# Self-attention: the denominator-reciprocal DMAs move from the SP queue to the ACT queue, and the pipeline lags after DEN_MOVED are lengthened

A Trainium2 kernel in raw Bass, reviewed for correctness before it was run.

## The reference

~~~python
import numpy as np
import jax
import jax.numpy as jnp
def _softmax(x, axis=-1):
    return jax.nn.softmax(x, axis=axis)
def _gelu(x):
    return jax.nn.gelu(x, approximate=True)
def _silu(x):
    return jax.nn.silu(x)
def _sigmoid(x):
    return jax.nn.sigmoid(x)
def _layernorm(x, axis=-1, eps=1e-05):
    m = jnp.mean(x, axis=axis, keepdims=True)
    v = jnp.var(x, axis=axis, keepdims=True)
    return (x - m) / jnp.sqrt(v + eps)
def _scatter_add(tgt, idx, src, axis=0):
    return tgt.at[idx].add(src)
def _segment_sum(src, seg, n):
    return jax.ops.segment_sum(src, seg, n)
kernel_name = 'mk_decoder_postln_d1_seqx_r2_e2dfc6'
def setup_inputs(seed: int=0):
    np.random.seed(seed)
    _w = jnp.asarray
    def _rec_inputs():
        import jax
        import jax.numpy as jnp
        _rk = jax.random.key(seed)
        x = 7.22e-05 + 1 * jax.random.normal(jax.random.fold_in(_rk, 1), (2, 2048, 512), jnp.float32)
        _lenS = 2048 - jax.random.randint(jax.random.fold_in(_rk, 7), (2,), 0, max(1, 2048 // 4) + 1, jnp.int32)
        _lenS2 = 77 - jax.random.randint(jax.random.fold_in(_rk, 8), (2,), 0, max(1, 77 // 4) + 1, jnp.int32)
        _ctx_1024P = jax.random.normal(jax.random.fold_in(_rk, 11), (2, 16, 512), jnp.float32)
        _ctx_1024c = jax.random.dirichlet(jax.random.fold_in(_rk, 511), 0.3 * jnp.ones((16,), jnp.float32), (2, 77))
        _ctx_1024t = jnp.einsum('bsk,bkd->bsd', _ctx_1024c, _ctx_1024P)
        _ctx_1024t = _ctx_1024t * jax.lax.rsqrt(jnp.mean(jnp.square(_ctx_1024t)) + 1e-12) * 0.953939
        ctx_1024 = 4.13588e-05 + 0.999923 * (_ctx_1024t + 0.3 * jax.random.normal(jax.random.fold_in(_rk, 611), (2, 77, 512), jnp.float32))
        _validS = jnp.arange(2048)[None, :] < _lenS[:, None]
        _validS2 = jnp.arange(77)[None, :] < _lenS2[:, None]
        _causal = jnp.tril(jnp.ones((2048, 2048), dtype=bool))
        mask_Bx1x1xS2_ff0 = jnp.where(jnp.ones((2, 1, 1, 77), dtype=bool), 0.0, -1000000000.0).astype(jnp.float32)
        return (x, ctx_1024, mask_Bx1x1xS2_ff0)
    x, ctx_1024, mask_Bx1x1xS2_ff0 = _rec_inputs()
    def _L0_attn_setup():
        import jax, jax.numpy as jnp
        import numpy as np
        B, T, D, H = (2, 1024, 512, 16)
        key = jax.random.key(seed)
        k0, k1, k2, k3 = jax.random.split(key, 4)
        s = 0.02
        return {'x': jax.random.normal(k0, (B, T, D), dtype=jnp.float32), 'Wqkv': jax.random.normal(k1, (3 * D, D), dtype=jnp.float32) * s, 'Wout': jax.random.normal(k2, (D, D), dtype=jnp.float32) * s, 'bout': jax.random.normal(k3, (D,), dtype=jnp.float32) * s}
    _L0_attn_all = _L0_attn_setup()
    _L0_attn_in = {k: v for k, v in _L0_attn_all.items() if k in ('Wqkv', 'Wout', 'bout')}
    del _L0_attn_all
    def _L0_xattn_setup():
        import jax, jax.numpy as jnp
        import numpy as np
        D_MODEL = 512
        NUM_HEADS = 16
        HEAD_DIM = D_MODEL // NUM_HEADS
        NEG = -1000000000.0
        def _split_heads(x):
            B, S, _ = x.shape
            return x.reshape(B, S, NUM_HEADS, HEAD_DIM).transpose(0, 2, 1, 3)
        key = jax.random.key(seed)
        ks = jax.random.split(key, 12)
        B, S = (4, 1024)
        scale = 1.0 / np.sqrt(D_MODEL)
        return {'q': jax.random.normal(ks[0], (B, S, D_MODEL), jnp.float32), 'k': jax.random.normal(ks[1], (B, S, D_MODEL), jnp.float32), 'v': jax.random.normal(ks[2], (B, S, D_MODEL), jnp.float32), 'mask': jnp.zeros((B, 1, 1, S), jnp.float32), 'Wq': jax.random.normal(ks[3], (D_MODEL, D_MODEL), jnp.float32) * scale, 'bq': jnp.zeros((D_MODEL,), jnp.float32), 'Wk': jax.random.normal(ks[4], (D_MODEL, D_MODEL), jnp.float32) * scale, 'bk': jnp.zeros((D_MODEL,), jnp.float32), 'Wv': jax.random.normal(ks[5], (D_MODEL, D_MODEL), jnp.float32) * scale, 'bv': jnp.zeros((D_MODEL,), jnp.float32), 'Wo': jax.random.normal(ks[6], (D_MODEL, D_MODEL), jnp.float32) * scale, 'bo': jnp.zeros((D_MODEL,), jnp.float32)}
    _L0_xattn_all = _L0_xattn_setup()
    _L0_xattn_in = {k: v for k, v in _L0_xattn_all.items() if k in ('Wq', 'bq', 'Wk', 'bk', 'Wv', 'bv', 'Wo', 'bo')}
    del _L0_xattn_all
    def _L0_ffn_setup():
        import jax, jax.numpy as jnp
        import numpy as np
        D_MODEL = 512
        D_FF = 2048
        N_EXPERTS = 8
        D_EXPERT = D_FF // N_EXPERTS
        TOP_K = 2
        LB_WEIGHT = 0.01
        B, S = (4, 1024)
        def _top_k_softmax(logits, k):
            vals, _ = jax.lax.top_k(logits, k)
            thresh = vals[..., -1:]
            masked = jnp.where(logits >= thresh, logits, -jnp.inf)
            return jax.nn.softmax(masked, axis=-1)
        key = jax.random.key(seed)
        ks = jax.random.split(key, 8)
        x = jax.random.normal(ks[0], (B, S, D_MODEL), dtype=jnp.float32)
        w1 = jax.random.normal(ks[1], (N_EXPERTS, D_MODEL, D_EXPERT), dtype=jnp.float32) * (1.0 / np.sqrt(D_MODEL))
        b1 = jnp.zeros((N_EXPERTS, D_EXPERT), dtype=jnp.float32)
        w2 = jax.random.normal(ks[2], (N_EXPERTS, D_EXPERT, D_MODEL), dtype=jnp.float32) * (1.0 / np.sqrt(D_EXPERT))
        b2 = jnp.zeros((N_EXPERTS, D_MODEL), dtype=jnp.float32)
        centroids = jax.random.normal(ks[3], (N_EXPERTS, D_MODEL), dtype=jnp.float32) * 0.02
        w_route = jax.random.normal(ks[4], (N_EXPERTS, D_MODEL), dtype=jnp.float32) * (1.0 / np.sqrt(D_MODEL))
        return {'x': x, 'w1': w1, 'b1': b1, 'w2': w2, 'b2': b2, 'centroids': centroids, 'w_route': w_route}
    _L0_ffn_all = _L0_ffn_setup()
    _L0_ffn_in = {k: v for k, v in _L0_ffn_all.items() if k in ('w1', 'b1', 'w2', 'b2', 'centroids', 'w_route')}
    del _L0_ffn_all
    return {'x': x, 'ctx_1024': ctx_1024, 'mask_Bx1x1xS2_ff0': mask_Bx1x1xS2_ff0, 'L0_attn_Wqkv': _L0_attn_in['Wqkv'], 'L0_attn_Wout': _L0_attn_in['Wout'], 'L0_attn_bout': _L0_attn_in['bout'], 'L0_xattn_Wq': _L0_xattn_in['Wq'], 'L0_xattn_bq': _L0_xattn_in['bq'], 'L0_xattn_Wk': _L0_xattn_in['Wk'], 'L0_xattn_bk': _L0_xattn_in['bk'], 'L0_xattn_Wv': _L0_xattn_in['Wv'], 'L0_xattn_bv': _L0_xattn_in['bv'], 'L0_xattn_Wo': _L0_xattn_in['Wo'], 'L0_xattn_bo': _L0_xattn_in['bo'], 'L0_ffn_w1': _L0_ffn_in['w1'], 'L0_ffn_b1': _L0_ffn_in['b1'], 'L0_ffn_w2': _L0_ffn_in['w2'], 'L0_ffn_b2': _L0_ffn_in['b2'], 'L0_ffn_centroids': _L0_ffn_in['centroids'], 'L0_ffn_w_route': _L0_ffn_in['w_route']}
def reference(x, ctx_1024, mask_Bx1x1xS2_ff0, L0_attn_Wqkv, L0_attn_Wout, L0_attn_bout, L0_xattn_Wq, L0_xattn_bq, L0_xattn_Wk, L0_xattn_bk, L0_xattn_Wv, L0_xattn_bv, L0_xattn_Wo, L0_xattn_bo, L0_ffn_w1, L0_ffn_b1, L0_ffn_w2, L0_ffn_b2, L0_ffn_centroids, L0_ffn_w_route):
    import jax
    import jax.numpy as jnp
    def _L0_attn_ref(x, Wqkv, Wout, bout):
        import jax, jax.numpy as jnp
        import numpy as np
        B, T, D, H = (2, 1024, 512, 16)
        b, t, d = x.shape
        h = H
        dh = d // h
        qkv = x @ Wqkv.T
        q, k, v = jnp.split(qkv, 3, axis=-1)
        def merge_heads(z):
            return z.reshape(b, t, h, dh).transpose(0, 2, 1, 3)
        q, k, v = map(merge_heads, (q, k, v))
        scale = dh ** (-0.5)
        dots = jnp.einsum('bhid,bhjd->bhij', q, k) * scale
        causal_mask = jnp.triu(jnp.ones((t, t), dtype=bool), 1)
        dots = jnp.where(causal_mask, -jnp.inf, dots)
        attn = jax.nn.softmax(dots, axis=-1)
        out = jnp.einsum('bhij,bhjd->bhid', attn, v)
        out = out.transpose(0, 2, 1, 3).reshape(b, t, d)
        return out @ Wout.T + bout
    def _L0_xattn_ref(q, k, v, mask, Wq, bq, Wk, bk, Wv, bv, Wo, bo):
        import jax, jax.numpy as jnp
        import numpy as np
        D_MODEL = 512
        NUM_HEADS = 16
        HEAD_DIM = D_MODEL // NUM_HEADS
        NEG = -1000000000.0
        def _split_heads(x):
            B, S, _ = x.shape
            return x.reshape(B, S, NUM_HEADS, HEAD_DIM).transpose(0, 2, 1, 3)
        qh = _split_heads(q @ Wq + bq)
        kh = _split_heads(k @ Wk + bk)
        vh = _split_heads(v @ Wv + bv)
        scores = jnp.einsum('bhqd,bhkd->bhqk', qh, kh) / jnp.sqrt(jnp.asarray(HEAD_DIM, jnp.float32))
        attn = jax.nn.softmax(scores + mask * NEG, axis=-1)
        out = jnp.einsum('bhqk,bhkd->bhqd', attn, vh)
        B, H, Sq, Dh = out.shape
        out = out.transpose(0, 2, 1, 3).reshape(B, Sq, H * Dh)
        return out @ Wo + bo
    def _L0_ffn_ref(x, w1, b1, w2, b2, centroids, w_route):
        import jax, jax.numpy as jnp
        import numpy as np
        D_MODEL = 512
        D_FF = 2048
        N_EXPERTS = 8
        D_EXPERT = D_FF // N_EXPERTS
        TOP_K = 2
        LB_WEIGHT = 0.01
        B, S = (4, 1024)
        def _top_k_softmax(logits, k):
            vals, _ = jax.lax.top_k(logits, k)
            thresh = vals[..., -1:]
            masked = jnp.where(logits >= thresh, logits, -jnp.inf)
            return jax.nn.softmax(masked, axis=-1)
        eps = 1e-12
        x_norm = x / jnp.maximum(jnp.linalg.norm(x, axis=-1, keepdims=True), eps)
        c_norm = centroids / jnp.maximum(jnp.linalg.norm(centroids, axis=-1, keepdims=True), eps)
        cos_scores = jnp.einsum('bsd,ed->bse', x_norm, c_norm)
        route_scores = jnp.einsum('bsd,ed->bse', x, w_route)
        logits = cos_scores + route_scores
        gates = _top_k_softmax(logits, TOP_K)
        h = jax.nn.gelu(jnp.einsum('bsd,edh->bseh', x, w1) + b1, approximate=False)
        expert_out = jnp.einsum('bseh,ehd->bsed', h, w2) + b2
        out = jnp.einsum('bse,bsed->bsd', gates, expert_out)
        return out
    x = _layernorm(x + _L0_attn_ref(x, L0_attn_Wqkv, L0_attn_Wout, L0_attn_bout), axis=-1)
    x = _layernorm(x + _L0_xattn_ref(x, ctx_1024, ctx_1024, mask_Bx1x1xS2_ff0, L0_xattn_Wq, L0_xattn_bq, L0_xattn_Wk, L0_xattn_bk, L0_xattn_Wv, L0_xattn_bv, L0_xattn_Wo, L0_xattn_bo), axis=-1)
    x = _layernorm(x + _L0_ffn_ref(x, L0_ffn_w1, L0_ffn_b1, L0_ffn_w2, L0_ffn_b2, L0_ffn_centroids, L0_ffn_w_route), axis=-1)
    return x
_drawn_inputs = setup_inputs
def setup_inputs(seed=0):
    import zlib
    import numpy as np
    out = dict(_drawn_inputs(seed))
    spreads = {'L0_xattn_bq': (0.0, 0.1),
     'L0_xattn_bk': (0.0, 0.1),
     'L0_xattn_bv': (0.0, 0.1),
     'L0_xattn_bo': (0.0, 0.1),
     'L0_ffn_b1': (0.0, 0.1),
     'L0_ffn_b2': (0.0, 0.1)}
    factors = {}
    for name, (base, spread) in spreads.items():
        noise = np.random.default_rng([zlib.crc32(name.encode()), seed]).standard_normal(out[name].shape)
        drawn = base * np.exp(spread * noise) if base else spread * noise
        out[name] = jnp.asarray(drawn.astype(out[name].dtype))
    for name, factor in factors.items():
        out[name] = (out[name] * factor).astype(out[name].dtype)
    return out
~~~

## The kernel before

This version passed the check below.

Parts that the change does not touch are left out, as marked.

~~~python
from contextlib import ExitStack
import concourse.bass as bass
from concourse import mybir
F32, F16, BF16 = mybir.dt.float32, mybir.dt.float16, mybir.dt.bfloat16
ALU, ACT, AX = mybir.AluOpType, mybir.ActivationFunctionType, mybir.AxisListType
B, T, D, H, DH = 2, 2048, 512, 16, 32
S2 = 77
E, DE = 8, 256
N = B * T
P = 128
KT = D // P
HG = P // DH
NG = H // HG
CH = 512
NC = N // CH
CPB = T // CH
TT = CH // P
FT = E * DE // P
EPS = 1e-5
NEG = -1e9
XS = 32.0
WS = 512.0
UN = 1.0 / (XS * WS)
QK = XS * XS
MASKED = -1e30
TERMS = ((0, 0), (1, 0), (0, 1))
class Count:
    def __init__(self, nc, stack, name, per):
        self.sem, self.per = stack.enter_context(nc.semaphore(name)), per
# ... lines 30 to 33 left out
def sems(nc, stack, name, n):
    return [stack.enter_context(nc.semaphore(f"{name}{s}")) for s in range(n)]
# ... lines 36 to 41 left out
def project(nc, S, xT, wqkvT, ctxT, wk, wv, woutT, wq, wo, w1, w2, centroids, routeT, smalls, bk, bv,
            q_parts, k_parts, v_rows, w_parts, k_blocks, v_ctx):
    OT = 2 * KT
    PER = OT + TT
    NB, NQ, NV, NU = 8, 4, 2, 2
    RAWS = 2
    KVC = B * S2
# ... lines 49 to 55 left out
    NP = len(pieces)
    KEEP = sum(dst is not None for _, dst, _ in pieces)
    SLOTS = [(u, o) for u in range(NC - 1) for o in (2, 6)]
    PIECE_AT = {SLOTS[n]: n for n in range(NP)}
    CTX, CENT = 4, 5
    ITEMS = []
# ... lines 62 to 67 left out
    NUMBER = {item: n for n, item in enumerate(ITEMS)}
# ... lines 69 to 71 left out
    with ExitStack() as stack:
        sb = lambda *a: stack.enter_context(nc.sbuf_tensor(*a))
        sem = lambda name: stack.enter_context(nc.semaphore(name))
# ... lines 75 to 91 left out
        prod = stack.enter_context(nc.psum_tensor("prod", [P, NB, CH], F32))
# ... lines 93 to 107 left out
        def piece_parts(n):
            dst = pieces[n][1]
            return dst if dst is not None else [cut[:, n % RAWS, s] for s in range(2)]
        @block.sync
        def _(sp):
# ... lines 113 to 123 left out
            def store_piece(n):
                if pieces[n][2] is not None:
                    sp.wait_ge(piece_lo, n + 1)
                    sp.dma_start(w_parts[pieces[n][2]], cut[:, n % RAWS]).then_inc(cut_stored[n % RAWS], 16)
# ... lines 128 to 140 left out
            for u in range(NC):
                for o in range(OT):
# ... lines 143 to 148 left out
                    n = PIECE_AT.get((u, o - 1))
                    if n is not None:
                        store_piece(n)
                        if n + RAWS < NP:
# ... lines 153 to 177 left out
            for a in range(RAWS):
                sp.wait_ge(cut_stored[a], 16 * sum(p[2] is not None and n % RAWS == a for n, p in enumerate(pieces)))
            sp.wait_ge(kv_stored, 32)
            sp.wait_ge(small_loaded, 16 * len(smalls))
# ... lines 182 to 192 left out
        def _(act):
# ... lines 194 to 202 left out
            def split_piece(n):
                act.wait_ge(raw_loaded[n % RAWS], 16 * (n // RAWS + 1))
                done = sum(p[2] is not None and k % RAWS == n % RAWS for k, p in enumerate(pieces[:n]))
                if pieces[n][2] is not None and done:
                    act.wait_ge(cut_stored[n % RAWS], 16 * done)
                nc.scalar.activation(piece_parts(n)[0], raw[:, n % RAWS], ACT.Copy, scale=WS).then_inc(piece_hi, 1)
# ... lines 209 to 212 left out
            for u in range(NC):
# ... lines 214 to 227 left out
                if u == CTX:
                    act.wait_ge(cleared, 1)
                    act.wait_ge(ctx_loaded, 48)
                    for g in range(NG):
                        n = NUMBER["key", u, g]
                        act.wait_ge(prod_ready, n + 1)
                        for h in range(HG):
                            rows = slice(h * DH, (h + 1) * DH)
                            last = nc.scalar.activation(
                                blocks[rows, :, g, h * S2:(h + 1) * S2],
# ... lines 238 to 314 left out
                    w_parts_, x_parts = (w_hi, w_lo), (x_hi, x_lo)
                    for s, (t, (a, b)) in enumerate((t, ab) for t in range(KT) for ab in TERMS):
                        if m < OT:
                            lhs, rhs = w_parts_[a][:, t, m * P:(m + 1) * P], x_parts[b][:, u % NU, t]
                        else:
                            j = m - OT
                            lhs, rhs = x_parts[a][:, u % NU, t, j * P:(j + 1) * P], w_parts_[b][:, t, 2 * D:3 * D]
                        last = nc.tensor.matmul(bank, lhs, rhs, start=(s == 0), stop=(s == 3 * KT - 1))
                    last.then_inc(prod_ready, 1)
                if u == CTX:
                    pe.wait_ge(ctx_loaded, 48)
                    pe.wait_ge(kv_raw_loaded, 32)
                    for g in range(NG):
                        bank = product(NUMBER["key", u, g])
                        for t in range(KT):
                            last = nc.tensor.matmul(bank[:, 0:KVC], raw_k[:, t * D + g * P:t * D + (g + 1) * P],
                                                    ctx[:, t], start=(t == 0), stop=(t == KT - 1))
                        last.then_inc(prod_ready, 1)
                    for b in range(B):
                        bank = product(NUMBER["val", u, b])
                        for t in range(KT):
                            last = nc.tensor.matmul(bank[0:S2], ctx[:, t, b * S2:(b + 1) * S2],
                                                    raw_v[:, t * D:(t + 1) * D], start=(t == 0), stop=(t == KT - 1))
                        last.then_inc(prod_ready, 1)
                if u == CENT:
                    pe.wait_ge(consts, 3)
                    pe.wait_ge(cent_ready, 1)
                    bank = product(NUMBER["cent", u, 0])
                    for t in range(KT):
                        last = nc.tensor.transpose(bank[:, t * E:(t + 1) * E], cent[:, t * P:(t + 1) * P],
                                                   S["ident"][0:E, 0:E])
                    last.then_inc(prod_ready, 1)
def self_attention(nc, S, x_rows, q_parts, k_parts, v_rows, o_parts, inv_rows):
    NR = 3 * DH
    NM = NR + 2
    GROUPS = B * NG
    LAPS = GROUPS // 2
    KU = [(c, kt) for c in range(CPB) for kt in range((c + 1) * TT)]
    VU = [(c, kt, h) for c, kt in KU for h in range(HG)]
    AUX = []
    LATER = 4
    for c in range(CPB):
        items = [("max", c, (j, h, s)) for j in range(TT) for h in range(HG) for s in range(c + 1)]
        AUX += items[:LATER] + [("rows", c - 1, None)] * (c > 0) + items[LATER:]
    AUX.append(("rows", CPB - 1, None))
    LAST_MAX = [max(n for n, x in enumerate(AUX) if x[:2] == ("max", c)) for c in range(CPB)]
    NKU, NVU, NAUX = len(KU), len(VU), len(AUX)
    POOLED = [[n for n, (k, kt) in enumerate(KU) if k == c and (kt >= c * TT or kt % 3 != 2)]
              for c in range(CPB)]
    ADDS = [n for tiles in POOLED for n in tiles[1:]]
    NP = 5
    RING = 3
    VALUES, SUMS = 4, 6
    TOTALS = 8
    TAKEN = VALUES + 1, TOTALS + 1
    DEN_MOVED = TAKEN[1] + 1
    INVERTED = DEN_MOVED + 6
    INV_STORED = INVERTED + 1
    INV_LOADED = INV_STORED + 4
    SCALED = INV_LOADED + 4
    UPPER = SCALED + 6
    LOWER = UPPER + 2
    STORED = LOWER + 1
    TAIL = STORED + 1
    REFILLED = [TAIL + 20 * c for c in range(CPB)]
    READY = 6
    SCALE = DH ** -0.5 / QK
    LAST_TILE = [max(n for n, k in enumerate(KU) if k[0] == c) for c in range(CPB)]
    CHUNK_OF = {t: c for c, t in enumerate(LAST_TILE)}
    def schedule():
        off = lambda c, kt: max(kt - c * TT, 0) * P
        steps = [0.06 + 0.6 * (CH - off(c, kt)) / CH for c, kt, _ in VU]
        busy = [0.0] * NVU
        for t in LAST_TILE:
            busy[(t * HG + HG - 1 + INVERTED) % NVU] += 0.2
        cost = []
        for what, c, unit in AUX:
            if what == "rows":
                cost.append(1.0 if c < CPB - 1 else 2.0)
            else:
                j, _, s = unit
                cost.append(0.06 + 0.53 * (1.0 if s < c else (j + 1) / TT))
        rate = (sum(cost) + sum(busy)) / sum(steps)
        ends = [sum(cost[:n + 1]) for n in range(NAUX)]
        spent = [sum(rate * a - b for a, b in zip(steps[:u], busy[:u])) for u in range(NVU + 1)]
        def done(u, lead):
            t = spent[u % NVU] + lead + (u // NVU) * ends[-1]
            laps, rest = divmod(t, ends[-1])
            return int(laps) * NAUX + sum(e <= rest + 1e-9 for e in ends)
        lead = 0.0
        starts = [min(n for n, v in enumerate(VU) if v[0] == c) for c in range(CPB)]
        turns = [n for n, x in enumerate(AUX) if x[0] == "rows"]
        while any(done(starts[c] - READY, lead) <= turns[c] for c in range(CPB)):
            lead += 0.2
        most = 0
        out = []
        for u in range(NVU + 1):
            most = max(most, done(u, lead))
            out.append(most)
        out[NVU] = out[0] + NAUX
        return out
    DONE = schedule()
    def done_by(p):
        return DONE[p % NVU] + p // NVU * NAUX
    def before(n, ring, per):
        k = n % per
        return n - ring if k >= ring else n - k - 1 - (per - 1 - k) % ring
    def adds_upto(k):
        return k // NKU * len(ADDS) + sum(
            max(sum(n <= k % NKU for n in tiles[1:]), tiles[0] <= k % NKU) for tiles in POOLED if tiles)
    def laps(engine, step):
        for s in range(TAIL):
            step(0, s, 0, None)
        with engine.Fori(0, LAPS - 1) as i:
            for s in range(TAIL, TAIL + 2 * NVU):
                step(i, s, None, None)
        for s in range(TAIL, TAIL + 2 * NVU):
            step(LAPS - 1, s, None, 2 * NVU)
    def unit_at(s, lag, first, end):
        p = s - lag
        return None if (first is not None and p < first) or (end is not None and p >= end) else p
    def tile_at(s, lag, first, end):
        p = unit_at(s, lag, first, end)
        return p // HG if p is not None and p % HG == HG - 1 else None
    def chunk_at(s, lag, first, end):
        k = tile_at(s, lag, first, end)
        return k // NKU * CPB + CHUNK_OF[k % NKU] if k is not None and k % NKU in CHUNK_OF else None
    AHEAD = AUX.index(("rows", 0, None)) + 10
    def aux_at(s, first, end):
        if first is not None:
            reached = [AHEAD + (done_by(TAIL) - AHEAD) * n // TAIL for n in (s, s + 1)]
        else:
            reached = done_by(s), done_by(s + 1)
        return [n for n in range(*reached) if end is None or n < 2 * NAUX]
    with ExitStack() as stack:
        sb = lambda *a: stack.enter_context(nc.sbuf_tensor(*a))
        ps = lambda *a: stack.enter_context(nc.psum_tensor(*a))
# ... lines 452 to 455 left out
        total = sb("total", [P, 2, HG, CH], F32)
        ones = sb("ones", [P, DH], F32)
        ident_f = sb("ident_f", [P, P], F32)
        ident = sb("ident_bf", [P, P], BF16)
# ... lines 460 to 464 left out
        o_raw = sb("o_raw", [P, 2, CH], F32)
        den = sb("den", [P, 2, CH], F32)
        inv_small = sb("inv_small", [P, 2, CH // DH], F32)
        inv = sb("inv", [P, 2, CH], F32)
        o_sb = sb("o_sb", [P, CH], F32)
        o_out = sb("o_out", [P, 2, 2, CH], F16)
# ... lines 471 to 474 left out
        made, const_ready, factors_ready = (stack.enter_context(nc.semaphore(s)) for s in
# ... lines 476 to 480 left out
        den_moved, inv_stored, inv_loaded = (stack.enter_context(nc.semaphore(s)) for s in
                                             ("den_moved", "inv_stored", "inv_loaded"))
        st_ready = Count(nc, stack, "st_ready", 2 * NVU)
        exp_done = Count(nc, stack, "exp_done", 2 * NVU)
        pv_done = Count(nc, stack, "pv_done", 2 * NKU)
        den_ready = Count(nc, stack, "den_ready", 2 * CPB)
        o_taken = Count(nc, stack, "o_taken", 2 * CPB)
        den_taken = Count(nc, stack, "den_taken", 2 * CPB)
        added = Count(nc, stack, "added", 2 * len(ADDS))
        s_ready = Count(nc, stack, "s_ready", 2 * NAUX)
        s_read = Count(nc, stack, "s_read", 2 * NAUX)
        max_ready = Count(nc, stack, "max_ready", 2 * CPB)
        upper_ready = Count(nc, stack, "upper_ready", 2 * CPB)
        recips = Count(nc, stack, "recips", 2 * CPB)
        scaled = Count(nc, stack, "scaled", 2 * CPB)
        o_hi_done = Count(nc, stack, "o_hi_done", 2 * CPB)
# ... lines 497 to 499 left out
        def _(pool):
# ... lines 501 to 520 left out
            def step(i, s, first, end):
                k = tile_at(s, 1, first, end)
                if k is not None and k % NKU in ADDS:
                    c, n = KU[k % NKU][0], adds_upto(k) - 1
                    starts = k % NKU == POOLED[c][1]
# ... lines 526 to 528 left out
                    if starts:
                        pool.wait_ge(den_ready.sem, den_ready.at(i, k // NKU * CPB + c - 2))
                        other = probs[:, (k // NKU * NKU + POOLED[c][0]) % NP]
                    else:
                        pool.wait_ge(added.sem, added.at(i, n - 1))
                        other = summed
                    last = nc.gpsimd.tensor_tensor(summed[:, :, off:], other[:, :, off:], probs[:, k % NP, :, off:],
                                                   ALU.add)
                    if starts and off:
                        last = nc.gpsimd.tensor_copy(summed[:, :, 0:off], other[:, :, 0:off])
                    last.then_inc(added.sem, 1)
                c = chunk_at(s, SCALED, first, end)
                if c is not None:
                    pool.wait_ge(inv_loaded, 16 * (2 * CPB * i + c + 1))
                    pool.wait_ge(split_done.sem, split_done.at(i, c - 1))
                    nc.gpsimd.tensor_tensor(o_sb[:], o_raw[:, c % 2], inv[:, c % 2],
                                            ALU.mult).then_inc(scaled.sem, 1)
                c = chunk_at(s, LOWER, first, end)
                if c is not None:
                    pool.wait_ge(o_hi_done.sem, o_hi_done.at(i, c))
                    nc.gpsimd.tensor_tensor(o_out[:, c % 2, 1], o_sb[:], o_out[:, c % 2, 0],
                                            ALU.subtract).then_inc(split_done.sem, 1)
            laps(pool, step)
        @block.sync
        def _(sp):
            def load(g, a, c):
                b, f = g // NG, (g % NG) * P
                cols = bass.ds(b * T + c * CH, CH)
                for rows, parts, order in ((k_pair[a][:, :, c * CH:(c + 1) * CH], k_parts, (0, 0, 1)),
                                           (q_pair[a][:, c], q_parts, (0, 1, 0))):
                    for r, part in enumerate(order):
                        sp.dma_start(rows[r * DH:(r + 1) * DH],
                                     parts[part, bass.ds(f, P), cols].rearrange("(h p) n -> p h n", p=DH)).then_inc(
                                         qk_loaded[a][c], 16)
                if c == 0:
                    sp.dma_start(v_sb[a][:], v_rows[bass.ds(b * T, T), bass.ds(f, P)].rearrange(
                        "(t p) f -> p t f", p=P)).then_inc(v_loaded[a], 16)
            def turn(i, n):
                c = n // NAUX * CPB + AUX[n % NAUX][1]
                sp.wait_ge(s_read.sem, s_read.at(i, n))
                for part in range(2):
                    sp.dma_start(q_pair[c // CPB % 2][NR + part:NR + part + 1, c % CPB].rearrange("a h n -> a (h n)"),
                                 max_rows[:, c % 2, part]).then_inc(rows_moved[c % 2], 16)
            def step(i, s, first, end):
                for n in aux_at(s, first, end):
                    if AUX[n % NAUX][0] == "rows":
                        turn(i, n)
                if end is not None and s == TAIL:
                    for a in range(2):
                        sp.wait_ge(o_stored[a], stored_at(CPB * (LAPS - 1)))
                    load_rows(sp, S, x_rows, o_parts, 0)
                for c in range(CPB):
                    k = tile_at(s, REFILLED[c], first, end)
                    if k is not None and k % NKU == NKU - 1 and (end is None or k < 0):
                        sp.wait_ge(pv_done.sem, pv_done.at(i, k))
                        load(2 * i + k // NKU + 2, k // NKU % 2, c)
                c = chunk_at(s, DEN_MOVED, first, end)
                if c is not None:
                    sp.wait_ge(den_taken.sem, den_taken.at(i, c))
                    sp.dma_start(inv_small[:, c % 2], den[0:P:DH, c % 2]).then_inc(den_moved, 16)
                c = chunk_at(s, INV_STORED, first, end)
                if c is not None:
                    sp.wait_ge(recips.sem, recips.at(i, c))
                    sp.dma_start(inv_rows[c % 2].rearrange("h (a b) -> (h a) b", b=CH // DH),
                                 inv_small[:, c % 2]).then_inc(inv_stored, 16)
                c = chunk_at(s, INV_LOADED, first, end)
                if c is not None:
                    sp.wait_ge(inv_stored, 16 * (2 * CPB * i + c + 1))
                    sp.dma_start(inv[:, c % 2], inv_rows[c % 2].rearrange("h (a n) -> h a n", a=1).broadcast_to(
                        [HG, DH, CH])).then_inc(inv_loaded, 16)
                c = chunk_at(s, STORED, first, end)
                if c is not None:
                    sp.wait_ge(split_done.sem, split_done.at(i, c))
                    g = 2 * i + c // CPB
                    b, f = g // NG, (g % NG) * P
                    sp.dma_start(o_parts[:, bass.ds(f, P), bass.ds(b * T + c % CPB * CH, CH)].rearrange(
                        "s p n -> p s n"), o_out[:, c % 2]).then_inc(o_stored[c % 2], 16)
            start_stored(sp, o_stored, rows_moved)
            for c in range(CPB):
                load(0, 0, c)
            for n in range(AHEAD):
                if AUX[n][0] == "rows":
                    turn(0, n)
            for c in range(CPB):
                if REFILLED[c] <= TAIL:
                    load(1, 1, c)
            laps(sp, step)
            for a in range(2):
                sp.wait_ge(o_stored[a], stored_at(CPB * LAPS))
                sp.wait_ge(rows_moved[a], stored_at(2 * CPB * LAPS))
        @block.scalar
        def _(act):
            exp_done.lead(act)
            o_taken.lead(act)
            den_taken.lead(act)
            o_hi_done.lead(act)
            upper_ready.lead(act)
            def upper(i, n):
                k = n // NAUX * CPB + AUX[n % NAUX][1]
                slot = n % (2 * NAUX) % RING
                act.wait_ge(s_ready.sem, s_ready.at(i, n))
                act.wait_ge(rows_moved[k % 2], stored_at(2 * (CPB * i + k // 2)))
                nc.scalar.activation(max_rows[:, k % 2, 0], s_ps[0:HG * TT, slot, 0:P], ACT.Copy,
                                     scale=-1.0 / QK).then_inc(upper_ready.sem, 1)
            def step(i, s, first, end):
                for n in aux_at(s, first, end):
                    if AUX[n % NAUX][0] == "rows":
                        upper(i, n)
                p = unit_at(s, 0, first, end)
                if p is not None:
                    c, kt, h = VU[p % NVU]
                    off = max(kt - c * TT, 0) * P
                    k = p // HG
                    act.wait_ge(st_ready.sem, st_ready.at(i, p))
                    if h == 0:
                        act.wait_ge(pv_done.sem, pv_done.at(i, k - NP))
                        act.wait_ge(added.sem, added.at(i, adds_upto(k - NP) - 1))
                    nc.scalar.activation(probs[:, k % NP, h, off:], st_ps[:, p % (2 * NVU) % RING, off:], ACT.Exp,
                                         scale=SCALE).then_inc(exp_done.sem, 1)
                c = chunk_at(s, TAKEN[0], first, end)
                if c is not None:
                    act.wait_ge(pv_done.sem, pv_done.at(i, c // CPB * NKU + LAST_TILE[c % CPB]))
                    act.wait_ge(scaled.sem, scaled.at(i, c - 2))
                    nc.scalar.activation(o_raw[:, c % 2], o_ps[:], ACT.Copy).then_inc(o_taken.sem, 1)
                c = chunk_at(s, TAKEN[1], first, end)
                if c is not None:
                    act.wait_ge(den_ready.sem, den_ready.at(i, c))
                    nc.scalar.activation(den[:, c % 2], den_ps[:], ACT.Copy, scale=1.0 / XS).then_inc(den_taken.sem, 1)
                c = chunk_at(s, UPPER, first, end)
                if c is not None:
                    act.wait_ge(scaled.sem, scaled.at(i, c))
                    act.wait_ge(o_stored[c % 2], stored_at(CPB * i + c // 2))
                    nc.scalar.activation(o_out[:, c % 2, 0], o_sb[:], ACT.Copy).then_inc(o_hi_done.sem, 1)
            for n in range(AHEAD):
                if AUX[n][0] == "rows":
                    upper(0, n)
            laps(act, step)
        @block.vector
        def _(dve):
            for count in (s_read, max_ready, recips):
                count.lead(dve)
            def aux(i, n):
                what, c, unit = AUX[n % NAUX]
                slot = n % (2 * NAUX) % RING
                k = n // NAUX * CPB + c
                dve.wait_ge(s_ready.sem, s_ready.at(i, n))
                if what == "rows":
                    dve.wait_ge(upper_ready.sem, upper_ready.at(i, k))
                    nc.vector.scalar_tensor_tensor(max_rows[:, k % 2, 1], s_ps[0:HG * TT, slot, 0:P], -1.0 / QK,
                                                   max_rows[:, k % 2, 0], ALU.mult,
                                                   ALU.subtract).then_inc(s_read.sem, 1)
                    return
                j, h, s = unit
                width = CH if s < c else (j + 1) * P
                nc.vector.reduce_max(seg_max[:, k % 2, h, j, s:s + 1], s_ps[:, slot, 0:width], AX.X).then_inc(s_read.sem, 1)
                if n % NAUX == LAST_MAX[c]:
                    dve.wait_ge(s_read.sem, s_read.at(i, n))
                    nc.vector.reduce_max(row_max[:], seg_max[:, k % 2, :, :, 0:c + 1], AX.X).then_inc(max_ready.sem, 1)
            def step(i, s, first, end):
                for n in aux_at(s, first, end):
                    aux(i, n)
                c = chunk_at(s, INVERTED, first, end)
                if c is not None:
                    dve.wait_ge(den_moved, 16 * (2 * CPB * i + c + 1))
                    nc.vector.reciprocal(inv_small[:, c % 2], inv_small[:, c % 2]).then_inc(recips.sem, 1)
            for n in range(AHEAD):
                aux(0, n)
            laps(dve, step)
        @block.tensor
        def _(pe):
            for count in (st_ready, pv_done, den_ready, s_ready):
                count.lead(pe)
            def aux(i, n):
                what, c, unit = AUX[n % NAUX]
                k = n // NAUX * CPB + c
                slot, a = n % (2 * NAUX) % RING, k // CPB % 2
                pe.wait_ge(s_read.sem, s_read.at(i, before(n, RING, 2 * NAUX)))
                if what == "rows":
                    pe.wait_ge(max_ready.sem, max_ready.at(i, k))
                    nc.tensor.transpose(s_ps[0:HG * TT, slot, 0:P], row_max[:].rearrange("p h j -> p (h j)"),
                                        ident_f[:]).then_inc(s_ready.sem, 1)
                    return
                j, h, s = unit
                if j == h == s == 0:
                    pe.wait_ge(qk_loaded[a][c], 6 * 16 * (i + k // (2 * CPB) + 1))
# ... lines 714 to 721 left out
            def scores(i, p):
# ... lines 723 to 734 left out
                last.then_inc(st_ready.sem, 1)
            heads = [slice(h * DH, (h + 1) * DH) for h in range(HG)]
            def values(i, k):
                c, kt = KU[k % NKU]
# ... lines 739 to 750 left out
            def sums(i, k):
# ... lines 752 to 755 left out
                if opens:
                    pe.wait_ge(den_taken.sem, den_taken.at(i, k // NKU * CPB + c - 1))
                for h, out in enumerate(heads):
                    last = nc.tensor.matmul(den_ps[out, :], ones[:], probs[:, k % NP, h], start=opens, stop=False)
                last.then_inc(pv_done.sem, 1)
            def totals(i, c):
                opens = all(n in POOLED[c % CPB] for n, (x, _) in enumerate(KU) if x == c % CPB)
                if opens:
                    pe.wait_ge(den_taken.sem, den_taken.at(i, c - 1))
                pe.wait_ge(added.sem, added.at(i, adds_upto(c // CPB * NKU + LAST_TILE[c % CPB]) - 1))
                for h, out in enumerate(heads):
                    last = nc.tensor.matmul(den_ps[out, :], ones[:], total[:, c % 2, h], start=opens, stop=True)
                last.then_inc(den_ready.sem, 1)
            def step(i, s, first, end):
                p = unit_at(s, 0, first, end)
                if p is not None:
                    scores(i, p)
                todo = aux_at(s, first, end)
                for n in todo[:1]:
                    aux(i, n)
                k = tile_at(s, VALUES, first, end)
                if k is not None:
                    values(i, k)
                k = tile_at(s, SUMS, first, end)
                if k is not None:
                    sums(i, k)
                c = chunk_at(s, TOTALS, first, end)
                if c is not None:
                    totals(i, c)
                for n in todo[1:]:
# ... lines 786 to 795 left out
def chains(nc, W, S, weights, x_rows, o_parts, mask, k_blocks, v_ctx, out):
    KS = HG * S2
    SCALE = DH ** -0.5
    USES = (["dve"] * TT + ["dve"] * TT + ["act"] * KT + ["dve"] * (TT * NG)
# ... lines 800 to 802 left out
    AT_S = AT_Q + KT
    AT_PV = AT_S + TT * NG
    AT_O = AT_PV + (HG + 1) * NG
    AT_TURN = [AT_PV + max(g * (HG + 1) - 1, 0) for g in range(NG)]
    AT_VAL = [AT_TURN[g + 1] + HG for g in range(NG - 1)] + [AT_O - 1]
    AT_T2 = AT_O + TT
    AT_R = AT_T2 + TT
    AT_G = AT_R + 1
    NUSE, CB, FB = len(USES), 4, 4
    UNITS = []
# ... lines 813 to 815 left out
    NUNIT = len(UNITS)
    F_USES = ["act" if kind == "hidden" else "dve" for kind, _, _ in UNITS]
    assert 2 * NUSE % CB == 0 and 2 * NUNIT % FB == 0
    PLAN = [("out", 1), ("norm1", 2), ("turn1", 3), ("query", 1), ("scores0", 3), ("scores1", 7), ("scores2", 7),
            ("scores3", 6), ("probs0", 0), ("probs1", 1), ("pv0", 1), ("probs2", 0), ("pv1", 1), ("probs3", 0),
            ("pv2", 3), ("pv3", 1), ("out2", 6), ("norm2", 3), ("turn2", 2), ("route", 4), ("gate", 0)]
    STAGES, FILL = zip(*PLAN)
    assert sum(FILL) == NUNIT
    FROM = [sum(FILL[:n]) for n in range(len(FILL))]
    LOOPED = (NC - 2) // 2
# ... lines 826 to 833 left out
    with ExitStack() as stack:
        sb = lambda *a: stack.enter_context(nc.sbuf_tensor(*a))
# ... lines 836 to 846 left out
        cps = stack.enter_context(nc.psum_tensor("cps", [P, CB, CH], F32))
        fps = stack.enter_context(nc.psum_tensor("fps", [P, FB, CH], F32))
        def count(name, per):
            return Count(nc, stack, name, 2 * per)
        def sem(name):
            return stack.enter_context(nc.semaphore(name))
# ... lines 853 to 938 left out
        def _(pool):
            lead(pool, (biased, rooted, probs_ready, norm_rooted), (rooted3,))
            def add_row(row, c):
                nc.gpsimd.tensor_tensor(x1[:], x1[:], row[:].rearrange("p (a n) -> p a n", a=1).broadcast_to(
                    [P, TT, D]), ALU.add).then_inc(c.sem, 1)
            def root(var, c, width):
                nc.gpsimd.tensor_tensor(var, var, power[:, 0:width], ALU.pow).then_inc(c.sem, 1)
            def chain(i, u, stage):
# ... lines 947 to 954 left out
                elif stage.startswith("scores"):
                    at_end = int(stage[-1])
                    for j in ([at_end - 1] if at_end else []) + ([at_end] if at_end == TT - 1 else []):
                        pool.wait_ge(inverted.sem, at(inverted, i, u, j))
                        nc.gpsimd.tensor_tensor(soft[:, j], soft[:, j], ssum[:, j, :].rearrange(
                            "p (h a) -> p h a", a=1).broadcast_to([P, H, S2]), ALU.mult).then_inc(probs_ready.sem, 1)
                elif stage == "out2":
                    pool.wait_ge(varied.sem, at(varied, i, u, 1))
# ... lines 963 to 1023 left out
        def _(dve):
# ... lines 1025 to 1058 left out
            def softmax_start(i, u, j):
                for g in range(NG):
                    bank = wait_product(i, u, AT_S + j * NG + g)
                    nc.vector.scalar_tensor_tensor(
                        soft[:, j, g * HG:(g + 1) * HG], bank[:, 0:KS].rearrange("p (h s) -> p h s", h=HG), SCALE,
                        mask_sb[:].rearrange("p (a s) -> p a s", a=1).broadcast_to([P, HG, S2]), ALU.mult,
                        ALU.add).then_inc(dve_read.sem, 1)
                dve.wait_ge(dve_read.sem, at(dve_read, i, u, nth(USES, AT_S + j * NG + NG - 1)))
                nc.vector.reduce_max(smax[:, j], soft[:, j], AX.X).then_inc(smaxed.sem, 1)
                dve.wait_ge(smaxed.sem, at(smaxed, i, u, j))
                nc.vector.tensor_tensor(soft[:, j], soft[:, j], smax[:, j].rearrange("p (h a) -> p h a", a=1)
                                        .broadcast_to([P, H, S2]), ALU.subtract).then_inc(shifted.sem, 1)
            def softmax_end(i, u, j):
                dve.wait_ge(exped.sem, at(exped, i, u, j))
# ... lines 1073 to 1075 left out
            def chain(i, u, stage):
# ... lines 1077 to 1118 left out
                elif stage == "route":
# ... lines 1120 to 1122 left out
                    bank = wait_product(i, u, AT_R)[:, 0:TT * 2 * E].rearrange("p (j n) -> p j n", j=TT)
                    wide = lambda a: a.rearrange("p (j a) -> p j a", a=1).broadcast_to([P, TT, E])
                    nc.vector.scalar_tensor_tensor(weight[:], bank[:, :, 0:E], UN, wide(rnorm[:]), ALU.mult,
                                                   ALU.mult).then_inc(routed.sem, 1)
# ... lines 1127 to 1133 left out
                    for r, step in ((0, 4), (half, 7)):
# ... lines 1135 to 1138 left out
                        nc.vector.tensor_tensor(chosen[:, r:r + half], logit[:, r:r + half],
                                                top[:, r:r + half, 1:2].broadcast_to([P, half, E]),
                                                ALU.is_ge).then_inc(routed.sem, 1)
                    dve.wait_ge(routed.sem, at(routed, i, u, 7))
                    nc.vector.tensor_tensor(logit[:], logit[:], top[:, :, 0:1].broadcast_to([P, TT, E]),
                                            ALU.subtract).then_inc(routed.sem, 1)
                elif stage == "gate":
# ... lines 1146 to 1151 left out
                    dve.wait_ge(routed.sem, at(routed, i, u, 11))
                    wide = gsum[:].rearrange("p (j a) -> p j a", a=1).broadcast_to([P, TT, E])
                    nc.vector.tensor_tensor(gates[:], weight[:], wide, ALU.mult).then_inc(routed.sem, 1)
                    nc.vector.scalar_tensor_tensor(gates_un[p][:], weight[:], UN, wide, ALU.mult,
# ... lines 1156 to 1185 left out
        def _(pe):
# ... lines 1187 to 1208 left out
            def chain(i, u, stage):
# ... lines 1210 to 1253 left out
                elif stage.startswith("pv"):
# ... lines 1255 to 1257 left out
                    for h in range(HG):
                        f = (g * HG + h) * DH
                        last = nc.tensor.matmul(bank[h * DH:(h + 1) * DH], vals[:, f:f + DH], turned(g)[:, h],
                                                start=True, stop=True)
                    last.then_inc(c_ready.sem, 1)
# ... lines 1263 to 1291 left out
def layer(nc, x_rows, xT, ctxT, mask, wqkvT, woutT, bout, wq, bq, wk, bk, wv, bv, wo, bo, w1, b1, w2, b2, centroids,
          routeT, out):
    dram = lambda name, shape, dt: nc.dram_tensor(name, shape, dt).ap()
    q_parts, k_parts, o_parts = (dram(n, [2, D, N], F16) for n in ("q_parts", "k_parts", "o_parts"))
    v_rows = dram("v_rows", [N, D], F32)
    inv_rows = dram("inv_rows", [2, HG, CH], F32)
    w_parts = dram("w_parts", [2 * KT, P, 2, KT * D], F16)
    k_blocks, v_ctx = dram("k_blocks", [B, P, NG * HG * S2], F32), dram("v_ctx", [B, S2, D], F32)
    with ExitStack() as stack:
        S = lasting(nc, stack)
        smalls = [(S["bout_bc"][:], bout.partition_broadcast(P)), (S["bo_bc"][:], bo.partition_broadcast(P)),
                  (S["bq_sb"][:], bq), (S["b1_sb"][:], b1), (S["b2_sb"][:], b2)]
        project(nc, S, xT, wqkvT, ctxT, wk, wv, woutT, wq, wo, w1, w2, centroids, routeT, smalls, bk, bv,
                q_parts, k_parts, v_rows, w_parts, k_blocks, v_ctx)
        self_attention(nc, S, x_rows, q_parts, k_parts, v_rows, o_parts, inv_rows)
        second_half(nc, S, x_rows, o_parts, mask, w_parts, k_blocks, v_ctx, out)
def lasting(nc, stack):
    S = {}
    for name, shape, dt in (("x1", [P, TT, D], F32), ("oT", [P, 2, KT, CH], F16), ("ident", [P, P], F32),
                            ("power", [P, H], F32), ("bout_bc", [P, D], F32), ("bo_bc", [P, D], F32),
                            ("bq_sb", [P, KT], F32), ("b1_sb", [P, FT], F32), ("b2_sb", [E, D], F32)):
        S[name] = stack.enter_context(nc.sbuf_tensor("keep_" + name, shape, dt))
    for name, shape in (("wout_p", [P, KT, D]), ("wq_p", [P, KT, D]), ("wo_p", [P, KT, D]),
                        ("route_p", [P, KT, 2 * E])):
        S[name] = [stack.enter_context(nc.sbuf_tensor(f"{name}_{s}", shape, F16)) for s in ("hi", "lo")]
    for name in ("x_loaded", "oT_loaded"):
        S[name] = stack.enter_context(nc.semaphore("half_" + name))
    return S
def second_half(nc, S, x_rows, o_parts, mask, w_parts, k_blocks, v_ctx, out):
    with ExitStack() as stack:
        W = dict(S)
        def resident(name, shape, dt):
            W[name] = stack.enter_context(nc.sbuf_tensor(name, shape, dt))
        for name, shape in (("w1_p", [P, KT, E * DE]), ("w2_p", [P, FT, D])):
            W[name] = [stack.enter_context(nc.sbuf_tensor(f"{name}_{s}", shape, F16)) for s in ("hi", "lo")]
        resident("work", [P, 2, TT * D], F32)
        for name, shape, dt in (("x2", [P, TT, D], F32), ("x2T", [P, 2, KT, CH], F16)):
            W[name] = [stack.enter_context(nc.sbuf_tensor(f"{name}_{a}", shape, dt)) for a in range(2)]
# ... lines 1330 to 1337 left out
_INPUTS = ["x", "ctx_1024", "mask_Bx1x1xS2_ff0", "L0_attn_Wqkv", "L0_attn_Wout", "L0_attn_bout", "L0_xattn_Wq",
           "L0_xattn_bq", "L0_xattn_Wk", "L0_xattn_bk", "L0_xattn_Wv", "L0_xattn_bv", "L0_xattn_Wo", "L0_xattn_bo",
           "L0_ffn_w1", "L0_ffn_b1", "L0_ffn_w2", "L0_ffn_b2", "L0_ffn_centroids", "L0_ffn_w_route"]
def kernel(**inputs):
# ... lines 1342 to 1356 left out
    handles = {k: nc.dram_tensor(f"{k}_in", v.shape, F32, kind="ExternalInput").ap() for k, v in arrays.items()}
    out = nc.dram_tensor("out", [N, D], F32, kind="ExternalOutput").ap()
# ... lines 1359 to 1362 left out
~~~

## The change

The three small DMAs that carry a chunk's softmax denominators (`den` to `inv_small`, `inv_small` to `inv_rows`, `inv_rows` broadcast to `inv`) are issued by the scalar engine, which already produces `den`. This takes them off the SP queue, where group loads, row turns and output stores could delay them. The lags from INVERTED to STORED grow, so that each wait should find its DMA finished and neither ACT, DVE nor Pool stalls on the round trip.

~~~diff
--- before.py
+++ after.py
@@ -367,15 +367,15 @@
     VALUES, SUMS = 4, 6
     TOTALS = 8
     TAKEN = VALUES + 1, TOTALS + 1
     DEN_MOVED = TAKEN[1] + 1
-    INVERTED = DEN_MOVED + 6
-    INV_STORED = INVERTED + 1
-    INV_LOADED = INV_STORED + 4
-    SCALED = INV_LOADED + 4
-    UPPER = SCALED + 6
-    LOWER = UPPER + 2
-    STORED = LOWER + 1
+    INVERTED = DEN_MOVED + 8
+    INV_STORED = INVERTED + 2
+    INV_LOADED = INV_STORED + 6
+    SCALED = INV_LOADED + 8
+    UPPER = SCALED + 8
+    LOWER = UPPER + 3
+    STORED = LOWER + 2
     TAIL = STORED + 1
     REFILLED = [TAIL + 20 * c for c in range(CPB)]
     READY = 6
     SCALE = DH ** -0.5 / QK
@@ -581,22 +581,8 @@
                     k = tile_at(s, REFILLED[c], first, end)
                     if k is not None and k % NKU == NKU - 1 and (end is None or k < 0):
                         sp.wait_ge(pv_done.sem, pv_done.at(i, k))
                         load(2 * i + k // NKU + 2, k // NKU % 2, c)
-                c = chunk_at(s, DEN_MOVED, first, end)
-                if c is not None:
-                    sp.wait_ge(den_taken.sem, den_taken.at(i, c))
-                    sp.dma_start(inv_small[:, c % 2], den[0:P:DH, c % 2]).then_inc(den_moved, 16)
-                c = chunk_at(s, INV_STORED, first, end)
-                if c is not None:
-                    sp.wait_ge(recips.sem, recips.at(i, c))
-                    sp.dma_start(inv_rows[c % 2].rearrange("h (a b) -> (h a) b", b=CH // DH),
-                                 inv_small[:, c % 2]).then_inc(inv_stored, 16)
-                c = chunk_at(s, INV_LOADED, first, end)
-                if c is not None:
-                    sp.wait_ge(inv_stored, 16 * (2 * CPB * i + c + 1))
-                    sp.dma_start(inv[:, c % 2], inv_rows[c % 2].rearrange("h (a n) -> h a n", a=1).broadcast_to(
-                        [HG, DH, CH])).then_inc(inv_loaded, 16)
                 c = chunk_at(s, STORED, first, end)
                 if c is not None:
                     sp.wait_ge(split_done.sem, split_done.at(i, c))
                     g = 2 * i + c // CPB
@@ -653,8 +639,22 @@
                 c = chunk_at(s, TAKEN[1], first, end)
                 if c is not None:
                     act.wait_ge(den_ready.sem, den_ready.at(i, c))
                     nc.scalar.activation(den[:, c % 2], den_ps[:], ACT.Copy, scale=1.0 / XS).then_inc(den_taken.sem, 1)
+                c = chunk_at(s, DEN_MOVED, first, end)
+                if c is not None:
+                    act.wait_ge(den_taken.sem, den_taken.at(i, c))
+                    act.dma_start(inv_small[:, c % 2], den[0:P:DH, c % 2]).then_inc(den_moved, 16)
+                c = chunk_at(s, INV_STORED, first, end)
+                if c is not None:
+                    act.wait_ge(recips.sem, recips.at(i, c))
+                    act.dma_start(inv_rows[c % 2].rearrange("h (a b) -> (h a) b", b=CH // DH),
+                                 inv_small[:, c % 2]).then_inc(inv_stored, 16)
+                c = chunk_at(s, INV_LOADED, first, end)
+                if c is not None:
+                    act.wait_ge(inv_stored, 16 * (2 * CPB * i + c + 1))
+                    act.dma_start(inv[:, c % 2], inv_rows[c % 2].rearrange("h (a n) -> h a n", a=1).broadcast_to(
+                        [HG, DH, CH])).then_inc(inv_loaded, 16)
                 c = chunk_at(s, UPPER, first, end)
                 if c is not None:
                     act.wait_ge(scaled.sem, scaled.at(i, c))
                     act.wait_ge(o_stored[c % 2], stored_at(CPB * i + c // 2))
~~~

## The check

The check is the build for the chip, then a run in the instruction-level simulator with its race detector on. The run must end, and the outputs must be finite and agree with the reference within bounds. The ways it can end:

A. it passes
B. a data race: two accesses to the same memory (SBUF, PSUM or DRAM) that nothing orders, a PSUM bank conflict among them
C. a semaphore race: a wait that different increments can meet, or an increment or clear that is not ordered with a wait and can change what the wait sees
D. deadlock or hang: instructions wait on each other for ever, whether the build finds the cycle, the simulator stops, or the run times out
E. NaN or inf turns up in an output or on the way
F. wrong values: finite, but they differ from the reference by more than the check allows
G. a read of memory that was never written or still holds another tile's data, or an access out of bounds
H. the build refuses the kernel: no space, an operand or instruction that the hardware rules do not allow, or a check of the builder such as low-precision accumulation
I. the chip stops the program with an error

## The review, before the run

**Numbers.** There are 40 tiles per group, so NVU = 160. Chunks end at units 15, 47, 95 and 159, then 175 and 207 in the next group. The smallest gap is 16 units, at a group boundary; the smallest gap over two chunks is 48. The new lags are DEN_MOVED 10, INVERTED 18, INV_STORED 20, INV_LOADED 26, SCALED 34, UPPER 42, LOWER 45, STORED 47, TAIL 48.

**Semaphores shared by successive DMAs.** `den_moved`, `inv_stored` and `inv_loaded` are single semaphores. Each needs DMA c finished, as known to the issuer, before DMA c+1 is issued. Other DMAs that may overlap have one semaphore per slot (`o_stored[c % 2]`, `rows_moved[c % 2]`).
- `den_moved`: ACT issues c+1 at p+26 at the earliest. It waited `recips` for c at p+20, which follows DVE's `den_moved` wait. Safe.
- `inv_stored`: c+1 is issued at p+36. ACT waited `inv_stored` for c at p+26. Safe.
- `inv_loaded`: c+1 is issued at p+16+26 = p+42. ACT's wait that proves Pool had passed its `inv_loaded` wait for c is `act.wait_ge(scaled.sem, scaled.at(i, c))` under UPPER, also at p+42. In `step`, the INV_LOADED block stands before the UPPER block. At s = 201, ACT therefore issues chunk 4's load before it waits for chunk 3's `scaled`.

**Other paths for that pair.** Chunk 3's load is issued at s = 185, and Pool waits for it at s = 193.
- ACT's `added` wait at unit 200 covers tile 45, which Pool adds at step 184, before 193.
- The `recips` and `inv_stored` waits for chunk 4 do not follow Pool's wait at step 193.
- PE's `totals` wait for chunk 4 falls at step 183. SP's wait on `split_done` for chunk 3 comes at 206.

Nothing orders the two. Pool's `pool.wait_ge(inv_loaded, 16 * (2 * CPB * i + c + 1))` for chunk 3 can therefore be met partly by chunk 4's increments. The Trainium skill's "DMA: Bandwidth & Descriptors" says DMAs in flight together on one semaphore can satisfy a wait early, and that sharing an issuing queue does not order completion.

The old version was ordered. SP passed STORED for c, with its `split_done` wait, at p+34, before INV_LOADED for c+1 at p+37. Moving the DMA to ACT lost that edge. The other gaps (32, 48, 64) put UPPER first, so only the seven group boundaries are exposed.

**Buffers.**
- `den`, `inv_small`, `inv`, `inv_rows`: two slots. Reuse comes at least 48 units later, after ACT's waits on `recips`, `inv_stored` and `scaled`. Safe, given a sound `inv_loaded` wait.
- `o_raw`: TAKEN[0] of c+2 at p+53 waits `scaled` for c, which Pool reaches at p+34. Safe.
- `o_sb`: SCALED for c+1 is at p+50, after LOWER for c at p+45, with the `split_done` wait. Safe.
- `o_out`: UPPER waits `o_stored[c % 2]`. Safe.

**Deadlock.** ACT p+20 needs DVE p+18, which needs ACT p+10. Pool p+34 needs ACT p+26, ACT p+42 needs Pool p+34, and Pool p+45 needs ACT p+42. Exp needs Pool adds about 16 steps back. There is no cycle.

In the prologue, rows for chunk 1 are AUX 53 and must precede `scores(16)`. The schedule forces at least 103 done by 48, so `30 + 73*16//48` = 54 are done by step 16. Refills start at 48 + 20c, well before the auxiliary matmuls that need them.

**Trips.** The last step minus STORED is 320, so unit 319 is stored. In the loop every chunk lag is below TAIL, so no new negative chunk index appears.

**Build and numerics.** Shapes, dtypes and access patterns are unchanged, and ACT may issue plain DMAs. The arithmetic is the same.

**Least trust:** the `inv_loaded` increments across a group boundary, where the ordering wait comes one block too late. The build passes if the checker takes one queue's completions as ordered.

A 0.15, B 0.06, C 0.72, D 0.03, E 0.01, F 0.01, G 0.01, H 0.01, I 0.00

Forecast: C.

## The result

The version failed with a semaphore race.

~~~text
SemaphoreRace: Activation (I-4482) increments semaphore 157:inv_loaded from 64 to 80 and is not ordered after Pool (I-2478)'s wait for it >= 64, which can be met by Activation (I-4377) (incremented it to 64) and also by this update: on hardware the wait may pass after either.
~~~

## The repair

A later version passed the same check. Against the failing version:

~~~diff
--- before.py
+++ after.py
@@ -472,20 +472,19 @@
         s_ps = ps("s_ps", [P, RING, CH], F32)
         o_ps = ps("o_ps", [P, CH], F32)
         den_ps = ps("den_ps", [P, CH], F32)
         made, const_ready, factors_ready = (stack.enter_context(nc.semaphore(s)) for s in
                                             ("made", "const_ready", "factors_ready"))
         qk_loaded = [sems(nc, stack, f"qk_loaded{a}_", CPB) for a in range(2)]
         v_loaded = sems(nc, stack, "v_loaded", 2)
         o_stored = sems(nc, stack, "o_stored", 2)
         rows_moved = sems(nc, stack, "rows_moved", 2)
-        den_moved, inv_stored, inv_loaded = (stack.enter_context(nc.semaphore(s)) for s in
-                                             ("den_moved", "inv_stored", "inv_loaded"))
+        den_moved, inv_stored, inv_loaded = (sems(nc, stack, s, 2) for s in ("den_moved", "inv_stored", "inv_loaded"))
         st_ready = Count(nc, stack, "st_ready", 2 * NVU)
         exp_done = Count(nc, stack, "exp_done", 2 * NVU)
         pv_done = Count(nc, stack, "pv_done", 2 * NKU)
         den_ready = Count(nc, stack, "den_ready", 2 * CPB)
         o_taken = Count(nc, stack, "o_taken", 2 * CPB)
         den_taken = Count(nc, stack, "den_taken", 2 * CPB)
         added = Count(nc, stack, "added", 2 * len(ADDS))
         s_ready = Count(nc, stack, "s_ready", 2 * NAUX)
         s_read = Count(nc, stack, "s_read", 2 * NAUX)
@@ -533,19 +532,19 @@
                         pool.wait_ge(added.sem, added.at(i, n - 1))
                         other = summed
                     last = nc.gpsimd.tensor_tensor(summed[:, :, off:], other[:, :, off:], probs[:, k % NP, :, off:],
                                                    ALU.add)
                     if starts and off:
                         last = nc.gpsimd.tensor_copy(summed[:, :, 0:off], other[:, :, 0:off])
                     last.then_inc(added.sem, 1)
                 c = chunk_at(s, SCALED, first, end)
                 if c is not None:
-                    pool.wait_ge(inv_loaded, 16 * (2 * CPB * i + c + 1))
+                    pool.wait_ge(inv_loaded[c % 2], 16 * (CPB * i + c // 2 + 1))
                     pool.wait_ge(split_done.sem, split_done.at(i, c - 1))
                     nc.gpsimd.tensor_tensor(o_sb[:], o_raw[:, c % 2], inv[:, c % 2],
                                             ALU.mult).then_inc(scaled.sem, 1)
                 c = chunk_at(s, LOWER, first, end)
                 if c is not None:
                     pool.wait_ge(o_hi_done.sem, o_hi_done.at(i, c))
                     nc.gpsimd.tensor_tensor(o_out[:, c % 2, 1], o_sb[:], o_out[:, c % 2, 0],
                                             ALU.subtract).then_inc(split_done.sem, 1)
             laps(pool, step)
@@ -637,29 +636,29 @@
                     act.wait_ge(scaled.sem, scaled.at(i, c - 2))
                     nc.scalar.activation(o_raw[:, c % 2], o_ps[:], ACT.Copy).then_inc(o_taken.sem, 1)
                 c = chunk_at(s, TAKEN[1], first, end)
                 if c is not None:
                     act.wait_ge(den_ready.sem, den_ready.at(i, c))
                     nc.scalar.activation(den[:, c % 2], den_ps[:], ACT.Copy, scale=1.0 / XS).then_inc(den_taken.sem, 1)
                 c = chunk_at(s, DEN_MOVED, first, end)
                 if c is not None:
                     act.wait_ge(den_taken.sem, den_taken.at(i, c))
-                    act.dma_start(inv_small[:, c % 2], den[0:P:DH, c % 2]).then_inc(den_moved, 16)
+                    act.dma_start(inv_small[:, c % 2], den[0:P:DH, c % 2]).then_inc(den_moved[c % 2], 16)
                 c = chunk_at(s, INV_STORED, first, end)
                 if c is not None:
                     act.wait_ge(recips.sem, recips.at(i, c))
                     act.dma_start(inv_rows[c % 2].rearrange("h (a b) -> (h a) b", b=CH // DH),
-                                 inv_small[:, c % 2]).then_inc(inv_stored, 16)
+                                 inv_small[:, c % 2]).then_inc(inv_stored[c % 2], 16)
                 c = chunk_at(s, INV_LOADED, first, end)
                 if c is not None:
-                    act.wait_ge(inv_stored, 16 * (2 * CPB * i + c + 1))
+                    act.wait_ge(inv_stored[c % 2], 16 * (CPB * i + c // 2 + 1))
                     act.dma_start(inv[:, c % 2], inv_rows[c % 2].rearrange("h (a n) -> h a n", a=1).broadcast_to(
-                        [HG, DH, CH])).then_inc(inv_loaded, 16)
+                        [HG, DH, CH])).then_inc(inv_loaded[c % 2], 16)
                 c = chunk_at(s, UPPER, first, end)
                 if c is not None:
                     act.wait_ge(scaled.sem, scaled.at(i, c))
                     act.wait_ge(o_stored[c % 2], stored_at(CPB * i + c // 2))
                     nc.scalar.activation(o_out[:, c % 2, 0], o_sb[:], ACT.Copy).then_inc(o_hi_done.sem, 1)
             for n in range(AHEAD):
                 if AUX[n][0] == "rows":
                     upper(0, n)
             laps(act, step)
@@ -683,19 +682,19 @@
                 nc.vector.reduce_max(seg_max[:, k % 2, h, j, s:s + 1], s_ps[:, slot, 0:width], AX.X).then_inc(s_read.sem, 1)
                 if n % NAUX == LAST_MAX[c]:
                     dve.wait_ge(s_read.sem, s_read.at(i, n))
                     nc.vector.reduce_max(row_max[:], seg_max[:, k % 2, :, :, 0:c + 1], AX.X).then_inc(max_ready.sem, 1)
             def step(i, s, first, end):
                 for n in aux_at(s, first, end):
                     aux(i, n)
                 c = chunk_at(s, INVERTED, first, end)
                 if c is not None:
-                    dve.wait_ge(den_moved, 16 * (2 * CPB * i + c + 1))
+                    dve.wait_ge(den_moved[c % 2], 16 * (CPB * i + c // 2 + 1))
                     nc.vector.reciprocal(inv_small[:, c % 2], inv_small[:, c % 2]).then_inc(recips.sem, 1)
             for n in range(AHEAD):
                 aux(0, n)
             laps(dve, step)
         @block.tensor
         def _(pe):
             for count in (st_ready, pv_done, den_ready, s_ready):
                 count.lead(pe)
             def aux(i, n):
~~~

## Why

**The lines.** `inv_loaded` is one semaphore for all chunks. ACT raises it with `[HG, DH, CH])).then_inc(inv_loaded, 16)`, and Pool waits with `pool.wait_ge(inv_loaded, 16 * (2 * CPB * i + c + 1))`. A running count needs chunk c's load to be known finished before the load for chunk c+1 is issued, and in the printed code Pool's wait for chunk c is the only wait on this semaphore that shows it. The changed lags and the place of the block in ACT's `step` break this.

**The arithmetic.** The new lags are INV_LOADED 26, SCALED 34 and UPPER 42. Chunk 3 ends at unit 159 and chunk 4, the first of the next group, at unit 175.
- Step 185: ACT issues chunk 3's load, which takes the semaphore from 48 to 64.
- Step 193: Pool waits for chunk 3, with 16 * (0 + 3 + 1) = 64.
- Step 201: ACT issues chunk 4's load, because 175 + 26 = 201. It takes the semaphore from 64 to 80.
- Step 201 as well: ACT waits `scaled` for chunk 3, because 159 + 42 = 201.

`scaled` is raised by Pool's multiply after its `inv_loaded` wait, so this ACT wait is the one that would prove Pool had passed. The UPPER block stands after the INV_LOADED block in `step`, so the load is issued first. No other wait closes the gap. ACT's `added` wait at unit 200 covers only Pool's work of step 184, and `scaled` under `TAKEN[0]` for chunk 4 asks only for chunk 2.

The tool's numbers match: a wait for 64 and an update from 64 to 80. Within a group the chunks are 32, 48 or 64 units apart, so UPPER comes first and the order holds.

**What lost the order.** The lags do it. Under the old ones, INV_LOADED of chunk c+1 fell at p+21+16 = p+37, with p the last unit of chunk c. SP had passed STORED of c, and its `split_done` wait, at p+34. ACT had passed UPPER of c at p+31. By this count the move to ACT alone would have stayed ordered (not run). The new lags on SP would not: STORED of c is at p+47 and the load at p+42 (not run).

**The repair.** `inv_loaded` becomes one semaphore per slot, raised as `inv_loaded[c % 2]` and waited as `16 * (CPB * i + c // 2 + 1)`. Eight chunks per lap give four per slot, and CPB is 4, so the count is right.

Chunk 4's load now raises the other semaphore and cannot help chunk 3's wait. The next load on the same semaphore is chunk c+2's. It comes at least 48 units after chunk c's, when ACT has long passed `scaled` for chunk c. This is a cure: only one load per semaphore can be outstanding against a wait.

**Lines that look unrelated to this message.** `den_moved` and `inv_stored` are split the same way. By the code both were already ordered. ACT waits `recips` for c, which follows DVE's `den_moved` wait, before moving c+1. ACT itself waits `inv_stored` for c before storing c+1. The tool stopped at one message, so no run shows how it would judge those two if only `inv_loaded` were split.

A smaller repair would split only `inv_loaded`, or place the UPPER block before the INV_LOADED block in ACT's `step` (both not run).

## On a chip

It likely does no harm here: the Trainium skill's "DMA: Bandwidth & Descriptors" says that with two DMAs in flight on one semaphore a wait can pass before the first has landed, but ACT waits `inv_stored` for chunk 4 before it issues chunk 4's load, and that store was issued on the same queue after chunk 3's load. The broadcast source has only HG = 4 rows outermost, so by that page's rule at most 4 engines take part and at least 12 of the 16 increments are written at issue. Harm would need chunk 3's load to be still in flight when ACT issues chunk 4's load at step 201, after its `inv_stored` wait; no run on a chip shows that.

## The review in hindsight

The review was right, down to the pair of chunks and the step. What decided it was asking, for each shared semaphore, which wait of the issuer proves that the consumer had passed, and then finding that this wait sat at the same step but one block later: "ACT therefore issues chunk 4's load before it waits for chunk 3's `scaled`." It then checked the `added`, `recips`, `inv_stored` and `totals` paths before calling the pair unordered.

One gap is the attribution. "Moving the DMA to ACT lost that edge" is true of SP's `split_done` edge, but it leaves out the lags. Under the old lags ACT passed UPPER of c at p+31, before the load at p+37, so by this count the move alone would have kept another edge (not run). The lengthened lags, which put UPPER at p+42 and the next load also at p+42, are what the race needs, together with the order of the blocks.

The reserve that the check might take "one queue's completions as ordered" did not come true. Both increments come from Activation, and the tool still says that the wait can be met by either, because the later one is not ordered after Pool's wait.

## What to carry to other kernels

When pipeline lags change, recompute for every running-count semaphore that successive DMAs raise whether some wait still orders the producer's next increment after the previous one or after the consumer's wait for it, using the smallest distance between units, which may lie at a group boundary. When two events of one engine fall on the same step, the order of blocks in that engine's step decides. Issuing both DMAs from one queue does not order the later increment after another engine's wait. One semaphore per buffer slot, with its count kept per slot, keeps the neighbouring chunk's increment away from the wait; the increment for the slot's next use must still be ordered after that wait or after the increments that it counts.
